# A change to a kernel

A Trainium2 kernel in raw Bass for eight cores. Each change is traced through the code before it is run; then its result is given, and at the end why.

## The inputs

From the reference program:

~~~python
kernel_name = 'mk_prb_d1_jaxref_2048_6394d0'
~~~

The reference program's inputs, by name, type and shape, before any split over the cores:

~~~text
L0_attn_x: float32 [8, 2048, 2048]
L0_attn_Wq: float32 [2048, 2048]
L0_attn_Wk: float32 [2048, 2048]
L0_attn_Wv: float32 [2048, 2048]
L0_attn_Wo: float32 [2048, 2048]
L0_ffn_ln1_w: float32 [2048]
L0_ffn_ln2_w: float32 [2048]
L0_ffn_Wq: float32 [2048, 2048]
L0_ffn_Wk: float32 [2048, 2048]
L0_ffn_Wv: float32 [2048, 2048]
L0_ffn_Wo: float32 [2048, 2048]
L0_ffn_A: float32 [2048, 16]
L0_ffn_B: float32 [16, 8192]
L0_ffn_W_in_base: float32 [8192, 2048]
L0_ffn_W_up_base: float32 [8192, 2048]
L0_ffn_W_down: float32 [2048, 8192]
~~~

## The kernel

This version passes the check below. Parts that the changes do not touch are left out, as marked.

~~~python
import numpy as np
import ml_dtypes
from contextlib import ExitStack
import concourse.bass as bass
import concourse.mybir as mybir
from concourse.bass_utils import run_bass_kernel_spmd
F32 = mybir.dt.float32
BF16 = mybir.dt.bfloat16
U8 = mybir.dt.uint8
AF = mybir.ActivationFunctionType
ALU = mybir.AluOpType
AX = mybir.AxisListType
D = 2048
NT = 2048
H = 16
HD = 128
FF = 8192
NJ = D // 128
NTB = NT // 512
NFC = FF // 128
RSQ_HD = float(1.0 / np.sqrt(HD))
KB = 1024
ONES_PAIR = float(np.array([0x3F803F80], np.uint32).view(np.float32)[0])
def _tile_lhsT(wT, bm=128, bk=128):
    K, M = wT.shape
    return np.ascontiguousarray(
        wT.reshape(K // bk, bk, M // bm, bm).transpose(2, 1, 0, 3).reshape(M // bm, bk, (K // bk) * bm))
def host_prep(inputs):
    f = np.float32
    g = {}
    def t_of(key):
        return np.ascontiguousarray(np.asarray(inputs[key], f).T)
    for nm, key in [("wq1t", "L0_attn_Wq"), ("wk1t", "L0_attn_Wk"), ("wo1t", "L0_attn_Wo"),
                    ("wq2t", "L0_ffn_Wq"), ("wk2t", "L0_ffn_Wk"),
                    ("wint", "L0_ffn_W_in_base"), ("wupt", "L0_ffn_W_up_base"),
                    ("wdnt", "L0_ffn_W_down")]:
        g[nm] = _tile_lhsT(t_of(key))
    g["wv1t"] = _tile_lhsT(t_of("L0_attn_Wv"), bm=256)
    g["wo2t"] = _tile_lhsT(np.asarray(inputs["L0_ffn_Wo"], f))
    g["wv2t"] = np.ascontiguousarray(np.asarray(inputs["L0_ffn_Wv"], f).reshape(H, 128, D))
    A = np.asarray(inputs["L0_ffn_A"], f)
    g["a_t"] = np.ascontiguousarray(A.reshape(NJ, 128, 16).transpose(1, 0, 2).reshape(128, NJ * 16))
    b4 = np.zeros((4, 32, FF), f)
    b4[:, 0:16, :] = np.asarray(inputs["L0_ffn_B"], f)
    g["b_t"] = b4.reshape(128, FF)
    g["ln1t"] = np.ascontiguousarray(np.asarray(inputs["L0_ffn_ln1_w"], f).reshape(NJ, 128).T)
    g["ln2t"] = np.ascontiguousarray(np.asarray(inputs["L0_ffn_ln2_w"], f).reshape(NJ, 128).T)
    half = HD // 2
    theta = 10000.0 ** (-np.arange(half, dtype=np.float64) * 2.0 / HD)
    ang = np.arange(NT, dtype=np.float64)[None, :] * theta[:, None]
    g["ropec"] = np.ascontiguousarray(np.concatenate([np.cos(ang), np.cos(ang)], axis=0).astype(f))
    g["ropes"] = np.ascontiguousarray(np.concatenate([np.sin(ang), -np.sin(ang)], axis=0).astype(f))
    i = np.arange(128)
    g["trim"] = (i[:, None] <= i[None, :]).astype(f).astype(ml_dtypes.bfloat16)
    g["ident"] = np.eye(128, dtype=f).astype(ml_dtypes.bfloat16)
    x = np.asarray(inputs["L0_attn_x"], f)
    xs = [(np.ascontiguousarray(x[c]), np.ascontiguousarray(x[c].T)) for c in range(x.shape[0])]
    return g, xs
class Once:
    def __init__(self, e):
        self.e = e
        self.seen = {}
    def wait_ge(self, sem, value):
        if self.seen.get(sem.name, 0) < value:
            self.e.wait_ge(sem, value)
            self.seen[sem.name] = value
def col0(qb, t):
    return max(0, t - 4 * qb) * 128
class Plan:
    def __init__(self):
        self.tiles = [(h, qb, t) for h in range(H) for qb in range(NTB) for t in range(4 * qb + 4)]
        self.nt = len(self.tiles)
        self.bank, self.prev, self.user = {}, {}, {}
        self.pj, self.rope, self.vev, self.fold, self.xt = {}, {}, {}, {}, {}
        self.ev2, self.nm = {}, {}
        self.ring, self.at = [5, 6, 7], 0
        self.weights = self.weight_order()
        self.slot, self.wval, self.loads = {}, {}, {}
        self.next_load = 0
        self.first_attention()
        self.second_attention()
    def last_tile(self, h):
        return 40 * h + 39
    def weight_order(self):
        o = [("q1", 0), ("k1", 0), ("v1", 0, 0), ("v1", 0, 1)]
        for h in range(H):
            if h + 1 < H:
                o += [("q1", h + 1), ("k1", h + 1)]
                if (h + 1) % 2 == 0:
                    o += [("v1", (h + 1) // 2, 0), ("v1", (h + 1) // 2, 1)]
            for g in ([h - 1] if h else []) + ([h] if h == H - 1 else []):
                o += [("wo2", g), ("wv2", g)]
        o += [("wo1", ic) for ic in range(16)]
        for h in range(H):
            o += [("q2", h), ("k2", h)]
        return o
    def load(self, slot, after=None):
        if self.next_load < len(self.weights):
            name = self.weights[self.next_load]
            self.next_load += 1
            self.slot[name] = slot
            self.wval[name] = 16 * (1 + sum(1 for n in self.loads.values() if n == slot))
            self.loads[name] = slot
            if after is not None:
                self.frees.setdefault(after, []).append(name)
    def take(self, key, bank=None):
        if bank is None:
            bank = self.ring[self.at % len(self.ring)]
            self.at += 1
        self.bank[key] = bank
        self.prev[key] = self.user.get(bank)
        self.user[bank] = key
    def group(self, key):
        self.take(key)
        self.pj[key] = len(self.pj) + 1
        kind = key[0]
        for kinds, table in ((("q", "k"), self.rope), (("v",), self.vev), (("woa", "wva"), self.fold),
                             (("wo1",), self.xt), (("q2", "k2"), self.ev2)):
            if kind in kinds:
                table[key] = len(table) + 1
    def first_attention(self):
        self.frees = {}
        for s in range(4):
            self.load(s)
        for what, key in LN_ORDER:
            if what == "turn":
                for u in range(2):
                    self.take(("turn", key, u), 2 * (key % 2) + u)
            elif what == "first":
                self.group(key)
        for w, key in ((("q1", 0), ("q", 0, 3)), (("k1", 0), ("k", 0, 3)),
                       (("v1", 0, 0), ("v", 0, 7)), (("v1", 0, 1), ("v", 0, 7))):
            self.load(self.slot[w], key)
        self.steps1 = [([], [], []) for _ in range(self.nt + LAG)]
        queue = []
        def pump(budget, out):
            while budget > 0 and queue:
                key, j, cost = queue.pop(0)
                if j == 0:
                    self.group(key)
                out.append((key, j))
                if j == self.length(key) - 1:
                    self.release_first(key)
                budget -= cost
        for i, (pre, mid, post) in enumerate(self.steps1):
            if i < self.nt:
                h, qb, t = self.tiles[i]
                if t == 0 and qb == 0:
                    pump(1e9, pre)
                    if h + 1 < H:
                        queue += self.fill_first(h + 1)
                        rate = (272 if (h + 1) % 2 == 0 else 142) / 40
                    else:
                        rate = 106 / 40
                    for g in ([h - 1] if h else []) + ([h] if h == H - 1 else []):
                        queue += [(("woa", g), j, 0.4) for j in range(NJ)]
                        queue += [(("wva", g), j, 0.4) for j in range(NJ)]
                if i == self.rows_step:
                    for ic in range(3):
                        queue += [(("wo1", ic, 0), j, 1.0) for j in range(H)]
                self.take(("qk", i), i % 2)
            pump(rate * 0.5, mid)
            if i >= LAG:
                h, qb, t = self.tiles[i - LAG]
                if t == 0:
                    self.take(("sv", h, qb), 2 + (h * 4 + qb) % 2)
                    self.take(("dn", h, qb), 4)
            pump(rate * 0.5, post)
        pump(1e9, self.steps1[-1][2])
        self.ring, self.at = list(range(8)), 0
        for ic in range(16):
            for tb in range(1 if ic < 3 else 0, NTB):
                self.group(("wo1", ic, tb))
            self.load(self.slot["wo1", ic], ("wo1", ic, 3))
        for pr in range(8):
            self.take(("vp", pr))
        self.load(4, ("vp", 7))
        self.load(5, ("vp", 7))
    rows_step = 40 * (H - 1) + 4 + 3
    def fill_first(self, h):
        out = [((w, h, tb), j, 1.0) for w in "qk" for tb in range(NTB) for j in range(NJ)]
        if h % 2 == 0:
            out += [(("v", h, pr), j, 0.5) for pr in range(8) for j in range(2 * NJ)]
        return out
    def length(self, key):
        return 2 * NJ if key[0] == "v" else NJ
    def weight_of(self, key):
        return {"q": "q1", "k": "k1", "woa": "wo2", "wva": "wv2"}.get(key[0], key[0]), key[1]
    def release_first(self, key):
        kind = key[0]
        if kind in ("q", "k") and key[2] == 3 or kind in ("woa", "wva"):
            self.load(self.slot[self.weight_of(key)], key)
        if kind == "v" and key[2] == 7:
            for s in range(2):
                self.load(self.slot["v1", key[1] // 2, s], key)
    def second_attention(self):
        self.before2 = []
        self.steps2 = [([], [], []) for _ in range(self.nt + LAG)]
        self.rest2 = [[] for _ in range(self.nt + LAG)]
        queue = self.fill_second(0)
        def pump(budget, out):
            while budget > 0 and queue:
                key, j, cost = queue.pop(0)
                if j == 0 and key[0] in ("q2", "k2"):
                    self.group(key)
                if key[0] == "nm":
                    self.take(key)
                    self.nm[key] = len(self.nm) + 1
                out.append((key, j))
                if key[0] in ("q2", "k2") and key[2] == 3 and j == NJ - 1:
                    self.load(self.slot[key[0], key[1]], key)
                budget -= cost
        pump(1e9, self.before2)
        self.ring = [5, 6, 7]
        loads = adds = 0
        early = [(kind, jc) for jc in range(8) for kind in ("b11", "b22", "hc")]
        late = [(kind, jc) for jc in range(8) for kind in ("he", "b12")]
        for i, (pre, mid, post) in enumerate(self.steps2):
            if i < self.nt:
                h, qb, t = self.tiles[i]
                if t == 0 and qb == 0:
                    pump(1e9, pre)
                    if h + 1 < H:
                        queue += self.fill_second(h + 1)
                if i % 5 == 0 and h < 9:
                    if loads < 64:
                        self.rest2[i].append(("load", loads))
                        loads += 1
                    if loads - adds == 2 or loads == 64 and adds < 64 and self.rest2[i] == []:
                        self.rest2[i].append(("add", adds))
                        adds += 1
                if h == 8 and qb == 1 and t == 0:
                    self.rest2[i].append(("rows", 0))
                if h >= 9 and i % 8 == 0 and early:
                    self.rest2[i].append(("piece", early.pop(0)))
                if h == H - 1 and i % 2 == 1 and late:
                    self.rest2[i].append(("piece", late.pop(0)))
                if i == self.nt - 16:
                    self.rest2[i].append(("sums", 0))
                self.take(("qk2", i), QKB2[i % 3])
            pump(138 / 40 * 0.5, mid)
            if i >= LAG:
                h, qb, t = self.tiles[i - LAG]
                if t == 0:
                    self.take(("sv2", h, qb), 2 + (h * 4 + qb) % 2)
            pump(138 / 40 * 0.5, post)
        pump(1e9, self.steps2[-1][2])
        assert not early and not late and adds == 64 and not queue
    def fill_second(self, h):
        out, pend = [], []
        for w in ("q2", "k2"):
            for tb in range(NTB):
                for j in range(NJ):
                    out.append(((w, h, tb), j, 1.0))
                    if j == 8 and len(pend) > 1:
                        out.append((("nm", h, pend.pop(0)), 0, 1.0))
                pend.append((0 if w == "q2" else 4) + tb)
        out += [(("nm", h, c), 0, 1.0) for c in pend]
        return out + [(("nend", h), 0, 0.0)]
def ffn_jobs():
    for hf in range(2):
        for ch in range(2):
            for p in range(16):
                yield "gate", hf, ch, p
                yield "up", hf, ch, p
            for ic in range(16):
                yield "down", hf, ch, ic
JOBS = list(ffn_jobs())
PAIR_JOBS = [n for n, job in enumerate(JOBS) if job[0] != "down"]
PAIR_NO = {n: k for k, n in enumerate(PAIR_JOBS)}
DOWN_NO = {n: k for k, n in enumerate(n for n, job in enumerate(JOBS) if job[0] == "down")}
NR = 3
def layernorm_order():
    for t in range(NT // 128):
        yield "norm", t
        if t:
            yield from turned(t - 1)
    yield from turned(NT // 128 - 1)
def turned(t):
    yield "turn", t
    if t % 2 == 0 and t:
        yield "first", ("v", 0, t // 2 - 1)
    if t % 4 == 0 and t:
        yield "first", ("q", 0, t // 4 - 1)
    if t % 4 == 1 and t > 1:
        yield "first", ("k", 0, t // 4 - 1)
    if t == NT // 128 - 1:
        yield from [("first", ("v", 0, 7)), ("first", ("q", 0, 3)), ("first", ("k", 0, 3))]
LN_ORDER = list(layernorm_order())
LAG = 3
QKB2 = (0, 1, 4)
SEMS = (
    "tri idn ln1 ln2 rc rs at const x0 x1 x2 x3 x4 x5 w0 w1 w2 w3 w4 w5 "
    "bn bnv std nrm turn rows rowa r0 r1 r2 xn xo0 xo1 xo2 xo3 "
    "pj rope vev fold qk sq pwa pwd msk sv arm rec p0 p1 p2 arep xt xd0 xd1 xd2 xd3 h1 "
    "vpm vpz vp vpe pj2 ev2 qsq nm nr nfd nfa qk2 ex msk2 sv2 rec2 mod rx0 rx1 rb0 rb1 res "
    "rh0 rh1 xi0 xi1 xp0 xp1 xp2 xp3 xp4 xp5 xp6 xp7 h2 m2z bb0 bb1 th ths thl lin m2 "
    "fw0 fw1 fw2 fs fp sn fv sg gu dn ob ob0 ob1 ob2 ob3 ob4 ob5"
).split()
def build():
    nc = bass.Bass("TRN2", target_bir_lowering=False)
    din = {}
    def dram_in(name, shape, dt=F32):
        din[name] = nc.dram_tensor(name, list(shape), dt, kind="ExternalInput").ap()
        return din[name]
    xN = dram_in("xnat", [NT, D])
    xT = dram_in("xt", [D, NT])
    for n, shape in [
        ("wq1t", [16, 128, 2048]), ("wk1t", [16, 128, 2048]), ("wv1t", [8, 128, 4096]),
        ("wo1t", [16, 128, 2048]), ("wq2t", [16, 128, 2048]), ("wk2t", [16, 128, 2048]),
        ("wo2t", [16, 128, 2048]), ("wv2t", [16, 128, 2048]),
        ("wint", [NFC, 128, 2048]), ("wupt", [NFC, 128, 2048]), ("wdnt", [16, 128, 8192]),
        ("a_t", [128, 256]), ("b_t", [128, FF]), ("ln1t", [128, NJ]), ("ln2t", [128, NJ]),
        ("ropec", [128, NT]), ("ropes", [128, NT]),
    ]:
        dram_in(n, shape)
    dram_in("trim", [128, 128], BF16)
    dram_in("ident", [128, 128], BF16)
    outT = nc.dram_tensor("outt", [D, NT], F32, kind="ExternalOutput").ap()
    xn_sp = nc.dram_tensor("xn_sp", [NJ, 128, NT], BF16, kind="Internal").ap()
    rows_sp = nc.dram_tensor("rows_sp", [3, NT], F32, kind="Internal").ap()
    base_sp = nc.dram_tensor("base_sp", [NJ, NTB, 128, 512], F32, kind="Internal").ap()
    th_sp = nc.dram_tensor("th_sp", [16, 1024], F32, kind="Internal").ap()
    def weight_src(name):
        k = name[0]
        if k == "v1":
            return din["wv1t"][name[1]][:, name[2] * 2048:(name[2] + 1) * 2048]
        return din[{"q1": "wq1t", "k1": "wk1t", "wo1": "wo1t", "q2": "wq2t", "k2": "wk2t",
                    "wo2": "wo2t", "wv2": "wv2t"}[k]][name[1]]
    plan = Plan()
    tiles, NTL = plan.tiles, plan.nt
    with ExitStack() as ctx:
        NW = 6
        O_XN, O_AO, O_W = 0, 64 * KB, 128 * KB
        O_C = O_W + NW * 4 * KB
        O_A = O_C + 2 * KB
        O_B = O_A + 32 * KB
        TOTAL = O_B + 21 * KB
        start = (nc.sbuf_base + 31) // 32 * 32
        ctx.enter_context(nc.sbuf_tensor("arena", [128, TOTAL], U8))
        def at(name, cols, dt, off, rows=128):
            return nc.alloc_sbuf_tensor_at(name, [rows, cols], dt, offset=start + off)
        XNALL = at("xn", NJ * 2048, BF16, O_XN)
        XN = [XNALL[:, j * 2048:(j + 1) * 2048] for j in range(NJ)]
        AO = [at(f"ao{j}", 2048, BF16, O_AO + j * 4 * KB) for j in range(H)]
        W = [at(f"w{j}", 2048, BF16, O_W + j * 4 * KB) for j in range(NW)]
        c = O_C
        TRI = at("tri", 128, BF16, c)
        ONES = at("ones", 128, BF16, c + 256)
        AT = at("at", 368, BF16, c + 512)
        LN1 = at("ln1s", NJ, F32, c + 1248)
        LN2 = at("ln2s", NJ, F32, c + 1312)
        WOA = at("woa", 256, BF16, c + 1376)
        NMX = at("nmax", 8, F32, c + 1888)
        NEGB = at("negb", H, F32, c + 1920)
        ROPEC = at("ropec_s", 2048, F32, O_A)
        ROPES = at("ropes_s", 2048, F32, O_A + 8 * KB)
        T1 = [at(f"tr{i}", 512, F32, O_A + (16 + 2 * i) * KB) for i in range(2)]
        V = [at(f"v{i}", 2048, BF16, O_A + (20 + 4 * i) * KB) for i in range(3)]
        K1 = [at(f"k{i}", 2048, BF16, O_B + 4 * i * KB) for i in range(2)]
        S4 = [at(f"sa{i}", 512, BF16, O_B + (8 + i) * KB) for i in range(5)]
        Z = [at(f"z{i}", 512, F32, O_B + (13 + 2 * i) * KB) for i in range(3)]
        ARM = at("arm", 512, F32, O_B + 19 * KB)
        XF = [at(f"xf{i}", 2048, F32, O_AO + 8 * i * KB) for i in range(6)]
        XM = [at(f"xm{i}", 2048, BF16, O_AO + (48 + 4 * i) * KB) for i in range(3)]
        c = O_AO + 60 * KB
        IDENT = at("ident_s", 128, BF16, c)
        BNS = [at(f"bns{i}", 24, F32, c + 256 + 96 * i) for i in range(2)]
        MV = at("mv", 32, F32, c + 448)
        VE = at("ve", 16, F32, c + 576)
        NM = at("nm", 16, F32, c + 640)
        RS = at("rs16", 16, F32, c + 704)
        NB = at("nb16", 16, F32, c + 768)
        MR = at("mr16", 16, F32, c + 832)
        RSH16 = at("rsh16", 16, F32, c + 896)
        Q0 = at("q0", 2048, BF16, O_W + 5 * 4 * KB)
        RSHREP = at("rshrep", 2048, F32, O_A)
        MREP = at("mrep", 2048, F32, O_A + 8 * KB)
        WVA = at("wva", 4096, BF16, O_W + 16 * KB)
        AREP = at("arep", 2048, F32, O_A + 24 * KB)
        XT = [at(f"xt{i}", 512, F32, O_B + 2 * i * KB) for i in range(4)]
        RX = [at(f"rx{i}", 512, F32, O_A + (16 + 2 * i) * KB) for i in range(2)]
        RB = [at(f"rb{i}", 512, F32, O_A + (20 + 2 * i) * KB) for i in range(2)]
        VP = at("vp", 16 * 1024 + 128, BF16, O_AO)
        Q2 = [at(f"qq{i}", 2048, BF16, O_AO + (36 + 4 * i) * KB) for i in range(2)]
        K2 = [at(f"kk{i}", 2048, BF16, O_AO + (44 + 4 * i) * KB) for i in range(2)]
        MOD = at("modn", 2048, F32, O_AO + 56 * KB)
        PT = [at(f"pt{i}", 512, BF16, O_B + i * KB) for i in range(5)]
        QSQ = [at(f"qs{i}", 512, BF16, O_B + (5 + i) * KB) for i in range(2)]
        ARM2 = at("armb", 512, F32, O_B + 7 * KB)
        TMP = at("tmpn", 512, F32, O_B + 16 * KB)
        HB, HD, HE = [at(f"h{n}", 4096, BF16, O_XN + 8 * i * KB) for i, n in enumerate("bde")]
        SUM = [[at(f"s{n}{i}", 1024, BF16, O_XN + (24 + 6 * i + 2 * j) * KB) for j, n in enumerate("abc")]
               for i in range(2)]
        GU = [at(f"gu{i}", 1024, BF16, O_XN + (36 + 2 * i) * KB) for i in range(32)]
        XNP = [at(f"xnp{i}", 512, BF16, O_XN + (56 + i) * KB) for i in range(8)]
        SG = {n: at(f"sg{n}", 512, F32, O_AO + (36 + 2 * i) * KB) for i, n in enumerate(("11", "12", "21", "22"))}
        OB = [at(f"ob{i}", 512, F32, O_AO + (44 + 2 * i) * KB) for i in range(6)]
        R = [at(f"r{i}", 4096, BF16, O_W + 8 * i * KB) for i in range(NR)]
        B11, B22, HA, HC = [at(f"h{n}", 4096, BF16, O_A + 8 * i * KB) for i, n in enumerate(("11", "22", "a", "c"))]
        SN = [{n: at(f"sn{n}{i}", 512, F32, O_B + (6 * i + 2 * j) * KB) for j, n in enumerate("431")}
              for i in range(2)]
        RSH = [[at(f"rh{hf}{i}", 512, F32, O_B + (10 - 2 * hf + 2 * i) * KB) for i in range(2)] for hf in range(2)]
        XNA = [at(f"xna{i}", 512, BF16, O_B + (14 + i) * KB) for i in range(2)]
        XNQ = [at(f"xnq{i}", 512, BF16, O_B + i * KB) for i in range(8)]
        MT = [at("mta", 512, F32, O_B + 16 * KB), at("mtb", 512, F32, O_B + 12 * KB)]
        THL = at("thl", 512, F32, O_B + 14 * KB)
        BB = [at(f"bb{i}", 512, BF16, O_B + (18 + i) * KB) for i in range(2)]
        M2 = at("m2", 512, BF16, O_B + 20 * KB)
        ps = [ctx.enter_context(nc.psum_tensor(f"ps{i}", [128, 512], F32)) for i in range(8)]
        S = {n: ctx.enter_context(nc.semaphore(f"s_{n}")) for n in SEMS}
        block = ctx.enter_context(nc.Block())
        vpv = VP[:, 0:16384].rearrange("p (t h c) -> p t h c", t=16, h=H)
        vp32 = VP[:].bitcast(F32)
        def qtile(h):
            return Q0 if h == 0 else AO[h]
        def vslice(k, h):
            o = (k * H + h) * 64
            return VP[:, o:o + 128]
        def blk(tb):
            return slice(tb * 512, (tb + 1) * 512)
        def arm_no(h, qb):
            return 2 * (4 * h + qb)
        def mod_no(h, qb):
            n = 4 * h + qb
            return n + 1 if h == 0 else 4 + 2 * (n - 4) + 2
        NTT = NT // 128
        def x_done(t):
            return 16 * (t // 6 + 1)
        xnv = XNALL[:].rearrange("p (j t) -> p j t", j=NJ)
        def res_store(ic, tb):
            n = 4 * ic + tb
            return S[f"rb{n % 2}"], 16 * (2 * (n // 2) + 2)
        base_at, count_n = {}, [0, 0, 0, 0]
        n_early = n_late = 0
        for key in plan.xt:
            if key[1] < 3 and key[2] == 0:
                n = n_early % 2
                n_early += 1
            else:
                n = (2 + n_late) % 4
                n_late += 1
            count_n[n] += 16
            base_at[key] = (n, count_n[n])
        def mask_no(i):
            h, qb, t = tiles[i]
            return 16 * h + 4 * qb + t - 4 * qb + 1
        ALL2 = plan.ev2["k2", H - 1, 3]
        LIN = [(6, 7), (4, 5)]
        H2_OPS = (80, 152)
        def banks(job):
            return dict(zip(("11", "21", "12", "22"), range(4) if job[0] == "gate" else range(4, 8)))
        def raw_done(n):
            return 32 * (n // NR + 1)
        def cols(tile, j):
            return tile[:, j * 512:(j + 1) * 512]
        @block.tensor
        def _(e):
            pe = Once(e)
            def bank_free(key):
                old = plan.prev[key]
                if old is None:
                    return
                k = old[0]
                if k == "turn":
                    pe.wait_ge(S["xn"], 2 * old[1] + old[2] + 1)
                elif k in ("q", "k"):
                    pe.wait_ge(S["rope"], 3 * plan.rope[old])
                elif k == "v":
                    pe.wait_ge(S["vev"], 2 * plan.vev[old])
                elif k in ("woa", "wva"):
                    pe.wait_ge(S["fold"], plan.fold[old])
                elif k == "wo1":
                    pe.wait_ge(S["xt"], plan.xt[old])
                elif k == "qk":
                    pe.wait_ge(S["sq"], old[1] + 1)
                elif k == "dn":
                    pe.wait_ge(S["arm"], arm_no(old[1], old[2]) + 1)
                elif k == "sv":
                    pe.wait_ge(S["arm"], arm_no(old[1], old[2]) + 2)
                elif k == "vp":
                    pe.wait_ge(S["vpe"], 2 * old[1] + 2)
                elif k in ("q2", "k2"):
                    pe.wait_ge(S["ev2"], plan.ev2[old])
                elif k == "nm":
                    pe.wait_ge(S["nr"], plan.nm[old])
                elif k == "qk2":
                    pe.wait_ge(S["ex"], old[1] + 1)
                elif k == "sv2":
                    pe.wait_ge(S["mod"], mod_no(old[1], old[2]))
            def weight(name):
                pe.wait_ge(S[f"w{plan.slot[name]}"], plan.wval[name])
                return W[plan.slot[name]]
# ... lines 494 to 540 left out
            def poly_qk(i):
                h, qb, t = tiles[i]
                o = col0(qb, t)
                pe.wait_ge(S["rope"], 3 * max(plan.rope["k", h, t // 4], plan.rope["q", h, qb]))
                bank_free(("qk", i))
                e.matmul(ps[i % 2][:, o:512], K1[h % 2][:, t * 128:(t + 1) * 128],
                         qtile(h)[:, qb * 512 + o:(qb + 1) * 512], start=True, stop=True).then_inc(S["qk"], 1)
            def poly_sv(i):
                h, qb, t = tiles[i]
                o = col0(qb, t)
                sv, first, last = plan.bank["sv", h, qb], t == 0, t == 4 * qb + 3
                s4 = S4[i % 5]
                if t >= 4 * qb:
# ... lines 554 to 558 left out
                pe.wait_ge(S["vev"], 2 * plan.vev["v", h // 2 * 2, 7])
                if first:
                    bank_free(("sv", h, qb))
                e.matmul(ps[sv][:, o:512], V[h % 3][:, t * 128:(t + 1) * 128], s4[:, o:512], start=first, stop=last)
                if first:
                    bank_free(("dn", h, qb))
                e.matmul(ps[4][:, o:512], ONES[:], s4[:, o:512], start=first, stop=last).then_inc(S["sv"], 1)
            for what, key in LN_ORDER:
                if what == "turn":
                    turn(key)
                elif what == "first":
                    for j in range(plan.length(key)):
                        proj(key, j)
            for i, (pre, mid, post) in enumerate(plan.steps1):
                for key, j in pre:
                    proj(key, j)
                if i < NTL:
                    poly_qk(i)
                for key, j in mid:
                    proj(key, j)
                if i >= LAG:
                    poly_sv(i - LAG)
                for key, j in post:
                    proj(key, j)
            for ic in range(16):
                for tb in range(1 if ic < 3 else 0, NTB):
                    for j in range(H):
                        proj(("wo1", ic, tb), j)
# ... lines 587 to 597 left out
            def proj2(key, j):
                if key[0] == "nend":
                    return
                b = plan.bank[key]
                if j == 0:
                    bank_free(key)
                if key[0] == "nm":
                    n = plan.nm[key]
                    pe.wait_ge(S["qsq"], n)
                    e.matmul(ps[b][:], ONES[:], QSQ[(n - 1) % 2][:], start=True, stop=True).then_inc(S["nm"], 1)
                    return
                w = weight((key[0], key[1]))
# ... lines 610 to 614 left out
            def soft_qk(i):
                h, qb, t = tiles[i]
                o = col0(qb, t)
                b = QKB2[i % 3]
                pe.wait_ge(S["ev2"], max(plan.ev2["k2", h, t // 4], plan.ev2["q2", h, qb]))
                bank_free(("qk2", i))
                e.matmul(ps[b][:, o:512], K2[h % 2][:, t * 128:(t + 1) * 128],
                         Q2[h % 2][:, qb * 512 + o:(qb + 1) * 512], start=True, stop=True).then_inc(S["qk2"], 1)
            def soft_sv(i):
                h, qb, t = tiles[i]
                o = col0(qb, t)
                sv, first, last = plan.bank["sv2", h, qb], t == 0, t == 4 * qb + 3
                if t >= 4 * qb:
                    pe.wait_ge(S["msk2"], mask_no(i))
                else:
                    pe.wait_ge(S["ex"], i + 1)
                pe.wait_ge(S["vpe"], 16)
                if first:
                    bank_free(("sv2", h, qb))
                e.matmul(ps[sv][:, o:512], vslice(t, h), PT[i % 5][:, o:512], start=first,
                         stop=last).then_inc(S["sv2"], 1)
            for key, j in plan.before2:
                proj2(key, j)
            for i, (pre, mid, post) in enumerate(plan.steps2):
                for key, j in pre:
                    proj2(key, j)
                if i < NTL:
                    soft_qk(i)
                for key, j in mid:
                    proj2(key, j)
                if i >= LAG:
                    soft_sv(i - LAG)
                for key, j in post:
                    proj2(key, j)
            def lin(hf):
                for i in range(2):
# ... lines 651 to 663 left out
                    m.then_inc(S["lin"], 1)
            def product(bank, lhs, rhs, first):
                for j in range(8):
                    m = e.matmul(ps[bank][:], lhs[:, j * 128:(j + 1) * 128], cols(rhs, j),
                                 start=first and j == 0, stop=j == 7, skip_group_check=not first)
                return m
            def pair(n, job):
# ... lines 671 to 740 left out
        def _(e):
# ... lines 742 to 755 left out
            def turned_copy(t):
                for u in range(2):
                    act.wait_ge(S["turn"], 2 * t + u + 1)
                    p = ps[plan.bank["turn", t, u]][:].bitcast(BF16)
                    e.activation(out=xnv[:, 8 * u:8 * u + 8, t * 128:(t + 1) * 128],
                                 in_=p.rearrange("p (j t) -> p j t", j=8), func=AF.Copy).then_inc(S["xn"], 1)
            def second_std():
                act.wait_ge(S["rows"], 4)
                e.activation(out=RSH16[:], in_=RSH16[:], func=AF.Ln).then_inc(S["rowa"], 1)
                act.wait_ge(S["rowa"], 1)
                e.activation(out=RSH16[:], in_=RSH16[:], func=AF.Exp, scale=-0.5).then_inc(S["rowa"], 1)
# ... lines 767 to 776 left out
            def ends(units):
                for key, j in units:
                    if key[0] == "v" and j == 2 * NJ - 1:
                        v_copy(key)
            def poly_sq(i):
                h, qb, t = tiles[i]
                o = col0(qb, t)
                if i >= 3 and (i - 3) % 2 == 0:
                    act.wait_ge(S["pwa"], (i - 3) // 2 + 1)
                elif i >= 3:
                    act.wait_ge(S["pwd"], (i - 3) // 2 + 1)
                act.wait_ge(S["qk"], i + 1)
                e.activation(out=Z[i % 3][:, o:512], in_=ps[i % 2][:, o:512], func=AF.Square).then_inc(S["sq"], 1)
            def poly_pow(i):
                h, qb, t = tiles[i]
                o = col0(qb, t)
                act.wait_ge(S["sq"], i + 1)
                act.wait_ge(S["sv"], i - 4)
                e.activation(out=S4[i % 5][:, o:512], in_=Z[i % 3][:, o:512], func=AF.Square).then_inc(S["pwa"], 1)
            def poly_rec(h, qb):
                n = arm_no(h, qb)
                act.wait_ge(S["arm"], n + 1)
                e.activation(out=ARM[:], in_=ARM[:], func=AF.Ln).then_inc(S["rec"], 1)
                act.wait_ge(S["rec"], n + 1)
                e.activation(out=ARM[:], in_=ARM[:], func=AF.Exp, scale=-1.0).then_inc(S["rec"], 1)
# ... lines 802 to 808 left out
            second_std()
            for i, (pre, mid, post) in enumerate(plan.steps1):
                ends(pre)
                if i < NTL:
                    poly_sq(i)
                if 1 <= i <= NTL and (i - 1) % 2 == 0:
                    poly_pow(i - 1)
                ends(mid)
                if i >= LAG:
                    h, qb, t = tiles[i - LAG]
                    if t == 4 * qb + 3:
                        poly_rec(h, qb)
                ends(post)
            act.wait_ge(S["vpm"], 1)
            act.wait_ge(S["vpz"], 2)
# ... lines 824 to 829 left out
            def norm_end(h):
                act.wait_ge(S["nfd"], 4 * h + 3)
                e.activation(out=NMX[:, 0:1], in_=NMX[:, 0:1], func=AF.Ln).then_inc(S["nfa"], 1)
                act.wait_ge(S["nfa"], 2 * h + 1)
                e.activation(out=NMX[:, 0:1], in_=NMX[:, 0:1], func=AF.Exp, scale=0.5).then_inc(S["nfa"], 1)
            def ends2(units):
                for key, j in units:
                    if key[0] == "nend":
                        norm_end(key[1])
            def soft_exp(i):
# ... lines 840 to 849 left out
            def soft_rec(h, qb, i):
# ... lines 851 to 859 left out
                e.activation(out=ARM2[0:16, :], in_=ARM2[0:16, :], func=AF.Exp, scale=-1.0).then_inc(S["rec2"], 1)
            ends2(plan.before2)
            for i, (pre, mid, post) in enumerate(plan.steps2):
                ends2(pre)
                if i < NTL:
                    soft_exp(i)
                ends2(mid)
                if i >= LAG:
                    h, qb, t = tiles[i - LAG]
                    if t == 4 * qb + 3:
                        soft_rec(h, qb, i - LAG)
                ends2(post)
            act.wait_ge(S["mod"], mod_no(H - 1, 3))
            e.activation(out=MOD[0:16, :], in_=MOD[0:16, :], func=AF.Tanh).then_inc(S["th"], 1)
            def snap(k, which, bank):
                act.wait_ge(S["fp"], 7 * k + "431".index(which) + 1)
                e.activation(out=SN[k % 2][which][:], in_=ps[bank][:], func=AF.Copy).then_inc(S["sn"], 1)
            def silu(dst, src):
                e.activation(out=dst, in_=src, func=AF.Silu).then_inc(S["sg"], 1)
# ... lines 879 to 904 left out
        def _(e):
# ... lines 906 to 918 left out
            def rows():
                dve.wait_ge(S["std"], 3 * NTT)
                e.tensor_scalar_mul(out=MR[:], in0=NB[:], scalar1=-1.0).then_inc(S["rows"], 1)
                e.tensor_tensor(out=RSH16[:], in0=MV[:].rearrange("p (t c) -> p t c", c=2)[:, :, 1], in1=RS[:],
                                op=ALU.mult).then_inc(S["rows"], 1)
                dve.wait_ge(S["rows"], 2)
                e.tensor_tensor(out=RSH16[:], in0=RSH16[:], in1=RS[:], op=ALU.mult).then_inc(S["rows"], 1)
                dve.wait_ge(S["rows"], 3)
                e.tensor_scalar_add(out=RSH16[:], in0=RSH16[:], scalar1=1e-6).then_inc(S["rows"], 1)
# ... lines 928 to 947 left out
            def fold(key):
                h, p = key[1], ps[plan.bank[key]]
                dve.wait_ge(S["pj"], plan.pj[key])
                if key[0] == "woa":
                    e.tensor_copy(out=WOA[:, h * 16:(h + 1) * 16], in_=p[:, 0:16]).then_inc(S["fold"], 1)
                else:
                    dve.wait_ge(S["qk"], plan.last_tile(0) + 1)
                    e.tensor_copy(out=WVA[:].rearrange("p (j c) -> p j c", j=NJ)[:, :, h * 16:(h + 1) * 16],
                                  in_=p[:, 0:256].rearrange("p (j c) -> p j c", j=NJ)).then_inc(S["fold"], 1)
            def wo1_out(key):
                ic, tb = key[1], key[2]
                n, done = base_at[key]
                dve.wait_ge(S["pj"], plan.pj[key])
                dve.wait_ge(S["p1"], 16)
                dve.wait_ge(S["qk"], plan.last_tile(14) + 1 if n < 2 else NTL)
                dve.wait_ge(S[f"xd{n}"], done - 16)
                e.tensor_tensor(out=XT[n][:], in0=ps[plan.bank[key]][:], in1=MREP[:, blk(tb)],
                                op=ALU.subtract).then_inc(S["xt"], 1)
            def ends(units):
                for key, j in units:
                    if j == plan.length(key) - 1:
                        if key[0] in ("q", "k"):
                            rope(key)
                        elif key[0] in ("woa", "wva"):
                            fold(key)
                        elif key[0] == "wo1":
                            wo1_out(key)
            def poly_pow(i):
                h, qb, t = tiles[i]
                o = col0(qb, t)
                dve.wait_ge(S["sq"], i + 1)
                dve.wait_ge(S["sv"], i - 4)
                e.tensor_tensor(out=S4[i % 5][:, o:512], in0=Z[i % 3][:, o:512], in1=Z[i % 3][:, o:512],
                                op=ALU.mult).then_inc(S["pwd"], 1)
            def poly_out(h, qb, i):
                n = arm_no(h, qb)
                dve.wait_ge(S["sv"], i + 1)
                dve.wait_ge(S["arm"], n)
                e.tensor_scalar_max(out=ARM[:], in0=ps[4][:], scalar1=1e-6).then_inc(S["arm"], 1)
                dve.wait_ge(S["rec"], n + 2)
                e.tensor_tensor(out=AO[h][:, blk(qb)], in0=ps[plan.bank["sv", h, qb]][:], in1=ARM[:],
                                op=ALU.mult).then_inc(S["arm"], 1)
            stats(0)
            for what, key in LN_ORDER:
                if what == "norm" and key + 1 < NTT:
                    stats(key + 1)
                elif what == "first" and key[0] != "v":
                    rope(key)
            rows()
            for i, (pre, mid, post) in enumerate(plan.steps1):
                ends(pre)
                if i == plan.rows_step:
                    dve.wait_ge(S["p2"], 16)
                    e.tensor_scalar_add(out=AREP[:], in0=AREP[:], scalar1=1.0).then_inc(S["arep"], 1)
                if 1 <= i <= NTL and (i - 1) % 2 == 1:
                    poly_pow(i - 1)
                ends(mid)
                if i >= LAG:
                    h, qb, t = tiles[i - LAG]
                    if t == 4 * qb + 3:
                        poly_out(h, qb, i - LAG)
                ends(post)
            for ic in range(16):
                for tb in range(1 if ic < 3 else 0, NTB):
                    wo1_out(("wo1", ic, tb))
                dve.wait_ge(S["p0"], 16)
# ... lines 1014 to 1021 left out
            def q2_out(key):
                which, h, tb = key
                dst = Q2 if which == "q2" else K2
                dve.wait_ge(S["pj2"], plan.ev2[key])
                if h >= 2:
                    dve.wait_ge(S["qk2"], plan.last_tile(h - 2) + 1)
                dve.wait_ge(S["pj"], plan.pj["wo1", 15, 3])
                e.tensor_copy(out=dst[h % 2][:, blk(tb)], in_=ps[plan.bank[key]][:]).then_inc(S["ev2"], 1)
            def norm_max(key):
                h, col = key[1], key[2]
                dve.wait_ge(S["nm"], plan.nm[key])
                dve.wait_ge(S["nfd"], 4 * h)
                e.reduce_max(out=NMX[:, col:col + 1], in_=ps[plan.bank[key]][:], axis=AX.X).then_inc(S["nr"], 1)
# ... lines 1035 to 1044 left out
            def ends2(units):
                for key, j in units:
                    if key[0] in ("q2", "k2") and j == NJ - 1:
                        q2_out(key)
                    elif key[0] == "nm":
                        norm_max(key)
                    elif key[0] == "nend":
                        norm_end(key[1])
            def soft_out(h, qb):
# ... lines 1054 to 1067 left out
            def residual(n):
                r, k, tb = n % 2, n // 2, n % 4
                dve.wait_ge(S[f"rx{r}"], 16 * (k + 1))
                dve.wait_ge(S["arep"], 1)
                e.tensor_tensor(out=RX[r][:], in0=RX[r][:], in1=AREP[:, blk(tb)], op=ALU.mult).then_inc(S["res"], 1)
                dve.wait_ge(S[f"rb{r}"], 16 * (2 * k + 1))
                dve.wait_ge(S["res"], 2 * n + 1)
                e.tensor_tensor(out=RB[r][:], in0=RB[r][:], in1=RX[r][:], op=ALU.add).then_inc(S["res"], 1)
            h2_n = {}
            def scaled(dst, src, jc, hf, i):
                e.scalar_tensor_tensor(out=dst, in0=src, scalar=LN2[:, jc:jc + 1], in1=RSH[hf][i][:], op0=ALU.mult,
                                       op1=ALU.mult).then_inc(S["h2"], 1)
                h2_n["n"] = h2_n.get("n", 0) + 1
            def mixed(dst, a, b, op):
                dve.wait_ge(S["h2"], h2_n["n"])
                e.tensor_tensor(out=dst, in0=a, in1=b, op=op).then_inc(S["h2"], 1)
                h2_n["n"] += 1
# ... lines 1085 to 1104 left out
            def sums(n):
# ... lines 1106 to 1114 left out
                e.tensor_tensor(out=a21, in0=a21, in1=a11, op=ALU.subtract).then_inc(S["fs"], 1)
            ends2(plan.before2)
            n_early = n_late = 0
            for i, (pre, mid, post) in enumerate(plan.steps2):
                ends2(pre)
                for what, n in plan.rest2[i]:
                    if what == "add":
# ... lines 1122 to 1130 left out
                    elif what == "piece":
                        dve.wait_ge(S["pj2"], ALL2)
                        piece(*n, 0, XNP[n_late % 8], S[f"xp{n_late % 8}"], 16 * (n_late // 8 + 1))
                        n_late += 1
                ends2(mid)
                if i >= LAG:
                    h, qb, t = tiles[i - LAG]
                    if t == 4 * qb + 3:
                        soft_out(h, qb)
                ends2(post)
            def lora(hf):
                for i in range(2):
# ... lines 1143 to 1204 left out
            for n, job in enumerate(JOBS):
                if job[0] == "gate" and job[2:] == (0, 0):
                    lora(job[1])
                if n + 1 < len(JOBS) and JOBS[n + 1][0] != "down":
                    sums(n + 1)
                if job[0] != "down":
# ... lines 1211 to 1225 left out
        def _(e):
            gp = Once(e)
            def wload(name):
                slot = plan.slot[name]
                gp.wait_ge(S[f"w{slot}"], plan.wval[name] - 16)
                e.dma_start(out=W[slot][:], in_=weight_src(name)).then_inc(S[f"w{slot}"], 16)
# ... lines 1232 to 1236 left out
            def freed(key):
                for name in plan.frees.get(key, []):
                    gp.wait_ge(S["pj"], plan.pj[key])
                    wload(name)
            def ends(units):
                for key, j in units:
                    if j == plan.length(key) - 1:
                        freed(key)
# ... lines 1245 to 1255 left out
            for key in (("v", 0, 7), ("q", 0, 3), ("k", 0, 3)):
                freed(key)
            for i, (pre, mid, post) in enumerate(plan.steps1):
                ends(pre)
                if 1 <= i <= NTL:
                    h, qb, t = tiles[i - 1]
                    if t >= 4 * qb:
                        poly_mask(i - 1)
                ends(mid)
                ends(post)
            for ic in range(16):
                freed(("wo1", ic, 3))
# ... lines 1268 to 1274 left out
            def square(key):
                which, h, tb = key
                src = (Q2 if which == "q2" else K2)[h % 2][:, blk(tb)]
                n = plan.ev2[key]
                for k in range(4):
                    gp.wait_ge(S[f"xd{k}"], count_n[k])
                gp.wait_ge(S["ev2"], n)
                gp.wait_ge(S["nm"], n - 2)
                e.tensor_tensor(out=QSQ[(n - 1) % 2][:], in0=src, in1=src, op=ALU.mult).then_inc(S["qsq"], 1)
            def ends2(units):
                for key, j in units:
                    if key[0] in ("q2", "k2") and j == NJ - 1:
                        square(key)
                        for name in plan.frees.get(key, []):
                            gp.wait_ge(S["pj2"], plan.ev2[key])
                            wload(name)
            def soft_mask(i):
                h, qb, t = tiles[i]
                o = col0(qb, t)
                pt = PT[i % 5]
                gp.wait_ge(S["ex"], i + 1)
                e.tensor_tensor(out=pt[:, o:o + 128], in0=pt[:, o:o + 128], in1=TRI[:],
                                op=ALU.mult).then_inc(S["msk2"], 1)
            def load_first():
                gp.wait_ge(S["pj2"], ALL2)
                for n in range(NR):
                    for u in range(2):
                        src = din["wint" if JOBS[n][0] == "gate" else "wupt"][2 * JOBS[n][3] + u]
                        e.dma_start(out=R[n][:, u * 2048:(u + 1) * 2048], in_=src).then_inc(S[f"fw{n}"], 16)
            ends2(plan.before2)
            for i, (pre, mid, post) in enumerate(plan.steps2):
                ends2(pre)
                if i == plan.last_tile(H - 2) + 1:
                    load_first()
                if i < NTL:
                    h, qb, t = tiles[i]
                    if t >= 4 * qb:
                        soft_mask(i)
                ends2(mid)
                ends2(post)
            def load_b(g):
                if g >= 2:
                    gp.wait_ge(S["fp"], 7 * (4 * (g - 2) + 3))
                gp.wait_ge(S[f"bb{g % 2}"], 16 * (g // 2))
                hg = g % 16
                e.dma_start(out=BB[g % 2][:], in_=din["b_t"][:, hg * 512:(hg + 1) * 512]).then_inc(S[f"bb{g % 2}"], 16)
# ... lines 1321 to 1340 left out
            for n, job in enumerate(JOBS):
                if n + NR < len(JOBS):
                    load_job(n + NR)
                if job[0] == "gate" and job[3] % 2 == 1:
# ... lines 1345 to 1348 left out
        def _(e):
            sp = Once(e)
            def load_x(t):
                if t >= 6:
                    sp.wait_ge(S["nrm"], t - 5)
                    sp.wait_ge(S[f"x{t % 6}"], x_done(t - 6))
                e.dma_start(out=XF[t % 6][:], in_=xN[t * 128:(t + 1) * 128, :]).then_inc(S[f"x{t % 6}"], 16)
# ... lines 1356 to 1376 left out
            def xn_out(tb):
                sp.wait_ge(S["xn"], 8 * (tb + 1))
                for jc in range(NJ):
                    r = jc % 4
                    sp.wait_ge(S[f"xo{r}"], 16 * (4 * tb + jc // 4))
                    e.dma_start(out=xn_sp[jc][:, blk(tb)], in_=XN[jc][:, blk(tb)]).then_inc(S[f"xo{r}"], 16)
            for tb in range(NTB):
                xn_out(tb)
            rows_out()
            def load_rows():
                sp.wait_ge(S["rope"], 3 * plan.rope["k", H - 1, 3])
                for r in range(3):
                    sp.wait_ge(S[f"r{r}"], 16)
                e.dma_start(out=RSHREP[:], in_=rows_sp[2].partition_broadcast(128)).then_inc(S["p0"], 16)
                e.dma_start(out=MREP[:], in_=rows_sp[1].partition_broadcast(128)).then_inc(S["p1"], 16)
                sp.wait_ge(S["sv"], plan.last_tile(14) + 1)
                e.dma_start(out=AREP[:], in_=rows_sp[0].partition_broadcast(128)).then_inc(S["p2"], 16)
            def base_out(key):
                n, done = base_at[key]
                sp.wait_ge(S["xt"], plan.xt[key])
                sp.wait_ge(S[f"xd{n}"], done - 16)
                e.dma_start(out=base_sp[key[1], key[2]], in_=XT[n][:]).then_inc(S[f"xd{n}"], 16)
            for i, (pre, mid, post) in enumerate(plan.steps1):
                if i == plan.rows_step:
                    load_rows()
                for key, j in pre + mid + post:
                    if key[0] == "wo1" and j == H - 1:
                        base_out(key)
            for ic in range(16):
                for tb in range(1 if ic < 3 else 0, NTB):
                    base_out(("wo1", ic, tb))
            def residual_load(n):
                ic, tb, r, k = n // 4, n % 4, n % 2, n // 2
                sp.wait_ge(S[f"rb{r}"], 16 * 2 * k)
                sp.wait_ge(S["sv"], NTL)
                sp.wait_ge(S[f"rx{r}"], 16 * k)
                e.dma_start(out=RX[r][:], in_=xT[ic * 128:(ic + 1) * 128, blk(tb)]).then_inc(S[f"rx{r}"], 16)
                q, done = base_at["wo1", ic, tb]
                sp.wait_ge(S[f"xd{q}"], done)
                e.dma_start(out=RB[r][:], in_=base_sp[ic, tb]).then_inc(S[f"rb{r}"], 16)
            def residual_store(n):
                r = n % 2
                sp.wait_ge(S["res"], 2 * n + 2)
                sp.wait_ge(S[f"rb{r}"], 16 * (2 * (n // 2) + 1))
                e.dma_start(out=base_sp[n // 4, n % 4], in_=RB[r][:]).then_inc(S[f"rb{r}"], 16)
# ... lines 1422 to 1432 left out
            def load_piece(kind, j, hf, dst, sem, before):
                jc = j if kind in ("b11", "b12") else 8 + j
                tb = 2 * hf + (kind in ("b22", "b12"))
                sp.wait_ge(sem, before)
                e.dma_start(out=dst[:], in_=xn_sp[jc][:, blk(tb)]).then_inc(sem, 16)
            def h2_count(pieces):
                return sum({"b11": 1, "b22": 2, "b12": 3, "hce": 3}.get(kind, 2) for kind, j in pieces)
            done = []
            n_early = n_late = 0
            for i in range(NTL):
                for what, n in plan.rest2[i]:
# ... lines 1444 to 1449 left out
                    elif what == "piece" and n[0] in ("b11", "b22", "hc"):
# ... lines 1451 to 1455 left out
                        load_piece(*n, 0, XNA[r], S[f"xi{r}"], 16 * (n_early // 2))
                        done.append(n)
                        n_early += 1
                    elif what == "piece":
# ... lines 1460 to 1463 left out
                        load_piece(*n, 0, XNP[r], S[f"xp{r}"], 16 * (n_late // 8))
                        done.append(n)
                        n_late += 1
            sp.wait_ge(S["th"], 1)
# ... lines 1468 to 1479 left out
            def store_block(m):
                part, ic, i = m // 32, m % 32 // 2, m % 2
                tb = 2 * (part // 2) + i
                sp.wait_ge(S["ob"], m + 1)
                sp.wait_ge(S[f"ob{m % 6}"], 16 * (2 * (m // 6) + 1))
                dst = outT[ic * 128:(ic + 1) * 128, blk(tb)] if part % 2 else base_sp[ic, tb]
                e.dma_start(out=dst, in_=OB[m % 6][:]).then_inc(S[f"ob{m % 6}"], 16)
# ... lines 1487 to 1511 left out
            for r in range(6):
                sp.wait_ge(S[f"ob{r}"], 16 * 2 * len(range(r, 128, 6)))
    return nc
def kernel(**inputs):
    g, xs = host_prep(inputs)
    nc = build()
    in_maps = []
    for c in range(8):
        m = dict(g)
        m["xnat"], m["xt"] = xs[c]
        in_maps.append(m)
    res = run_bass_kernel_spmd(nc, in_maps, core_ids=list(range(8)))
    outs = [np.ascontiguousarray(np.asarray(r["outt"], np.float32).T) for r in res.results]
    return np.stack(outs)
~~~

## The check

Each version is built for the chip and then run in the instruction-level simulator with its race detector on. The run must end, and the outputs must be finite and agree with the reference within bounds. A version can fail by a data race, a semaphore race, a deadlock, NaN or inf, wrong values, a read of memory that it has not written, or a refusal by the build. The simulator fills memory that was never written with NaN and refuses most reads of bytes that still belong to an earlier tile.

## Change 1, to the kernel above

~~~diff
--- before.py
+++ after.py
@@ -197,10 +197,15 @@
         self.before2 = []
         self.steps2 = [([], [], []) for _ in range(self.nt + LAG)]
         self.rest2 = [[] for _ in range(self.nt + LAG)]
-        queue = self.fill_second(0)
+        queue = self.fill_second()
+        ended, due = [-1], [0.0]
         def pump(budget, out):
-            while budget > 0 and queue:
+            due[0] += budget
+            while due[0] > 0 and queue:
                 key, j, cost = queue.pop(0)
+                due[0] -= cost
+                if key[0] == "nend":
+                    ended[0] = key[1]
                 if j == 0 and key[0] in ("q2", "k2"):
                     self.group(key)
                 if key[0] == "nm":
@@ -209,8 +214,10 @@
                 out.append((key, j))
                 if key[0] in ("q2", "k2") and key[2] == 3 and j == NJ - 1:
                     self.load(self.slot[key[0], key[1]], key)
-                budget -= cost
-        pump(1e9, self.before2)
+        while ended[0] < 0:
+            pump(1, self.before2)
+        pump(LEAD2, self.before2)
+        due[0] = 0.0
         self.ring = [5, 6, 7]
         loads = adds = 0
         early = [(kind, jc) for jc in range(8) for kind in ("b11", "b22", "hc")]
@@ -218,10 +225,8 @@
         for i, (pre, mid, post) in enumerate(self.steps2):
             if i < self.nt:
                 h, qb, t = self.tiles[i]
-                if t == 0 and qb == 0:
-                    pump(1e9, pre)
-                    if h + 1 < H:
-                        queue += self.fill_second(h + 1)
+                while ended[0] < h:
+                    pump(1, pre)
                 if i % 5 == 0 and h < 9:
                     if loads < 64:
                         self.rest2[i].append(("load", loads))
@@ -238,25 +243,28 @@
                 if i == self.nt - 16:
                     self.rest2[i].append(("sums", 0))
                 self.take(("qk2", i), QKB2[i % 3])
-            pump(138 / 40 * 0.5, mid)
+            pump(136 / 40 * 0.5, mid)
             if i >= LAG:
                 h, qb, t = self.tiles[i - LAG]
                 if t == 0:
                     self.take(("sv2", h, qb), 2 + (h * 4 + qb) % 2)
-            pump(138 / 40 * 0.5, post)
+            pump(136 / 40 * 0.5, post)
         pump(1e9, self.steps2[-1][2])
         assert not early and not late and adds == 64 and not queue
-    def fill_second(self, h):
+    def fill_second(self):
         out, pend = [], []
-        for w in ("q2", "k2"):
-            for tb in range(NTB):
-                for j in range(NJ):
-                    out.append(((w, h, tb), j, 1.0))
-                    if j == 8 and len(pend) > 1:
-                        out.append((("nm", h, pend.pop(0)), 0, 1.0))
-                pend.append((0 if w == "q2" else 4) + tb)
-        out += [(("nm", h, c), 0, 1.0) for c in pend]
-        return out + [(("nend", h), 0, 0.0)]
+        for h in range(H):
+            for w in ("q2", "k2"):
+                for tb in range(NTB):
+                    for j in range(NJ):
+                        out.append(((w, h, tb), j, 1.0))
+                        first = w == "q2" and tb == 0
+                        if first and j in (1, 6) and pend or not first and j == 8 and len(pend) > 1:
+                            out.append((pend.pop(0), 0, 1.0))
+                            if first and j == 6:
+                                out.append((("nend", h - 1), 0, 0.0))
+                    pend.append(("nm", h, (0 if w == "q2" else 4) + tb))
+        return out + [(key, 0, 1.0) for key in pend] + [(("nend", H - 1), 0, 0.0)]
 def ffn_jobs():
     for hf in range(2):
         for ch in range(2):
@@ -289,6 +297,7 @@
 LN_ORDER = list(layernorm_order())
 LAG = 3
 QKB2 = (0, 1, 4)
+LEAD2 = 8
 SEMS = (
     "tri idn ln1 ln2 rc rs at const x0 x1 x2 x3 x4 x5 w0 w1 w2 w3 w4 w5 "
     "bn bnv std nrm turn rows rowa r0 r1 r2 xn xo0 xo1 xo2 xo3 "
~~~

### Trace

1. Hunks in order.
 - Queue setup: `fill_second()` is built once for all heads; `ended` and `due` are new lists.
 - `pump`: budget is carried over in `due`, and `ended[0]` records the head of the last `nend`.
 - Before the loop: pump until `nend` of head 0, then `pump(LEAD2, ...)`, then `due[0] = 0.0`. This affects the `before2` units and their banks from the eight-bank ring.
 - Head start: `while ended[0] < h: pump(1, pre)` replaces draining the queue.
 - Rate 138 becomes 136 per 40 tiles.
 - `fill_second`: the last two `nm` and the `nend` of a head move into the first q2 block of the next head.
 - `LEAD2 = 8`.
 Touched by order only: Q2, K2, QSQ, NMX, NEGB, W slots, PSUM banks, and `pj2 ev2 qsq nm nr nfd nfa qk2`.

2. Contents of the queue. Head 0, q2 block 0: `pend` is empty, so no `nm`. Block 1 has one pending, so none. Blocks 2 to 7 each pop one at j=8, which leaves two. Head 1, block 0: one pops at j=1, one at j=6, then `("nend", 0)`. After that `pend` is empty, and block 0 is appended. Every later head costs 2+128+6 = 136. The tail adds two `nm` and `("nend", 15)`. That gives 128 `nm` and 16 `nend`, in the same order as the groups, so `plan.nm` of group n is n and equals `plan.ev2`.

3. Where does `before2` stop? Does a group stay open when the ring shrinks? Each `pump(1)` pops one unit of cost 1 and leaves due at 0. After the `nm` at j=6, the next call pops `nend` at cost 0 with due still 1, so j=7 follows. `pump(8)` then pops j=8..15. Block `("q2",1,0)` ends exactly there, 18 units into head 1. No group spans the change to `self.ring = [5, 6, 7]`. Any later user of banks 0 to 4 finds its predecessor in `prev`, and `bank_free` has branches for `q2`, `k2`, `nm`, `vp` and `wo1`.

4. Does the lead overwrite Q2 in use or deadlock? Each step adds 3.4, so 40 steps add 136 and each head starts 18 units into the next. `("q2",h+2,0)` lands in `Q2[h%2]`, and its copy waits `qk2 >= last_tile(h)+1` = 40h+40. Its j=15 is unit 136 of the 40 steps. At step 40h+39 the running sum is 132.6 before mid, 134.3 after mid (135 units popped), 136 after post. So j=15 comes in post, after `soft_qk(40h+39)` on PE. The vector engine therefore waits for a matmul already ahead on PE. A rounding excess could add one unit in post, but cannot bring unit 136 into mid. The margin is narrow, but it holds for h=0, a middle h and h=13.

5. Does the Q2/K2 rewrite race with `square` of head h? PE waited `qsq` for each `nm` of head h, and those come before `nend(h)`, hence before tile 40h (unit 127 of the earlier head's 40 steps, about step 37). `qk2` at 40h+40 is incremented later by PE, so the copy is ordered after the squares. The reads by `soft_qk` are covered by the same wait.

6. QSQ has two slots: `gp.wait_ge(S["nm"], n - 2)`. Can Pool wait for an `nm` that PE reaches only later? For an ordinary block n, `nm` n-2 is popped at j=8 of that block, before its square. For a head's first block, n-2 and n-1 are popped at j=1 and j=6. For the second block n+1, its need, n-1, is already popped. Block 2 pops the first block. For head 0 blocks 0 and 1 need values at most 0. No square precedes its release.

7. PE waits for `qsq`: can Pool be stuck behind `soft_mask(i)`? That waits `ex` i+1, from an exp whose matmul `soft_qk(i)` precedes the mid units. Pool runs the mask before `ends2(mid)`, so the orders match. No cycle arises from these lines.

8. Three-bank ring in the first block: the group takes a, the two `nm` take b and c, and the next group takes a again. Is that a collision or a cycle? The open block never gets its own bank back while open. The next group's `bank_free` waits `ev2` of the block just ended; step 4 shows that copy can run. It is a stall only. Vector work before it, such as `soft_out`, follows the same step order, and tile 40h+36 is not the last of its block.

9. NMX has one set of columns. Could `norm_max` of the next head overwrite it before `norm_end`? The next head's first `nm` comes at j=8 of its third block, after `nend` at j=6 of the first. It waits `nfd` at 4*h, with h its own head. The scalar side waits `nfd` 4h+3. The vector half of `norm_end` is partly left out; its place in the order is the same on both engines, since both scan the same lists. PE ignores `nend` by `return`.

10. NEGB for head h is needed at tile 40h. `nend(h)` was emitted about step 40h-3, so the `while ended[0] < h` loop never fires in the plan: ended is 0 at i=0, and 1 by i=40. The waits in `soft_exp` are left out.

11. Weights. Groups keep the order q2 h, k2 h, so `load` hands out slots in the same sequence. `("q2",1)` is in the first six loads, available to `before2`. `frees` is keyed on block 3, and Pool tests the same keys at j=15 with `pj2` at `plan.ev2[key]`.

12. End of the queue. At step 560 the queue is 18 units into head 15; 118 units and two `nm` remain, 120 at 3.4 per step, so empty by about step 595. `due` then grows unused. `load_first` at step 600 rewrites the W area only after `pj2` reaches `ALL2`, all groups being ahead on PE. The late pieces also wait `ALL2` on the vector engine. `assert ... not queue` holds.

13. `before2` now writes `Q2[1]` block 0 early: the copy waits `S["pj"]` for `("wo1",15,3)`, so AO's readers are finished. QSQ over the old O_B buffers is guarded by the `xd` waits in `square`.

14. No failing place was found. The riskiest access is the copy of `("q2",h+2,0)` into `Q2[h%2]`, closed by `dve.wait_ge(S["qk2"], plan.last_tile(h - 2) + 1)` together with unit 136 falling in post. Residual risk lies in the omitted halves of `norm_end` and `soft_exp`. The forecast is that the check will be passed.

Verdict before the run: it passes the check (chance of passing: 88 in 100).

### Result

The version passed the check. It also gave the right result on a Trainium2 chip.

## Why change 1 passed

A near version deadlocked:

~~~text
DeadlockException: Deadlock detected!
simulate(): machine quiescent with 5 timeline(s) still parked — deadlock:
  Core 0: PE waits for DVE, DVE waits for PE.
  Core 0: PE is stuck at I-10602 (EventSemaphore, just before kernel.py:618): s_ev2 (Sem162) is 16 and must be >= 17. DVE I-38002 (TensorCopy, kernel.py:1036) would add 1, but comes 1 instruction after I-38001, where DVE is stuck; 111 more instructions would add to it.
  Core 0: DVE is stuck at I-38001 (EventSemaphore, just before kernel.py:1036): s_qk2 (Sem168) is 33 and must be >= 40. PE I-10609 (Matmult, kernel.py:628) would add 1, but comes 7 instructions after I-10602, where PE is stuck; 606 more instructions would add to it.
[cut]
~~~

From that version to this one:

~~~diff
--- before.py
+++ after.py
@@ -199,8 +199,10 @@
         self.rest2 = [[] for _ in range(self.nt + LAG)]
         queue = self.fill_second()
-        ended = [-1]
+        ended, due = [-1], [0.0]
         def pump(budget, out):
-            while budget > 0 and queue:
+            due[0] += budget
+            while due[0] > 0 and queue:
                 key, j, cost = queue.pop(0)
+                due[0] -= cost
                 if key[0] == "nend":
                     ended[0] = key[1]
@@ -213,8 +215,8 @@
                 if key[0] in ("q2", "k2") and key[2] == 3 and j == NJ - 1:
                     self.load(self.slot[key[0], key[1]], key)
-                budget -= cost
         while ended[0] < 0:
             pump(1, self.before2)
         pump(LEAD2, self.before2)
+        due[0] = 0.0
         self.ring = [5, 6, 7]
         loads = adds = 0
@@ -258,7 +260,7 @@
                         out.append(((w, h, tb), j, 1.0))
                         first = w == "q2" and tb == 0
-                        if first and j in (4, 12) and pend or not first and j == 8 and len(pend) > 1:
+                        if first and j in (1, 6) and pend or not first and j == 8 and len(pend) > 1:
                             out.append((pend.pop(0), 0, 1.0))
-                            if first and j == 12:
+                            if first and j == 6:
                                 out.append((("nend", h - 1), 0, 0.0))
                     pend.append(("nm", h, (0 if w == "q2" else 4) + tb))
@@ -296,5 +298,5 @@
 LAG = 3
 QKB2 = (0, 1, 4)
-LEAD2 = 10
+LEAD2 = 8
 SEMS = (
     "tri idn ln1 ln2 rc rs at const x0 x1 x2 x3 x4 x5 w0 w1 w2 w3 w4 w5 "
~~~

The riskiest place is the copy of `("q2", h+2, 0)` into `Q2[h%2]`. It waits until the running count `qk2` covers the last score matmul of the head two back (`plan.last_tile(h - 2) + 1` in `q2_out`, whose `h` is the head being written), while PE soon needs that copy itself: with `self.ring = [5, 6, 7]` the group takes one bank, the two `nm` the other two, and the next group the first again, so `bank_free` waits `ev2`.

Two things keep it right: `due` carries the remainder, and the lead is 18 units. The block's j=15 is then unit 136 of 40 steps at 3.4, popped in post of the last step, after PE has issued tile 39; the next group's wait comes later.

The near version shows the alternative. `pump(1.7)` without carry pops two units, so four a step. `nend` at j=12 plus `LEAD2 = 10` gave a lead of 26 units. `("q2",2,0)` ended at unit 128, in step 31, and `("q2",2,1)` asked for the same bank in mid of step 32, when 33 score matmuls were out. This matches the message: PE needs `s_ev2` 17, the vector engine needs `s_qk2` 40 and sees 33. The pair is printed in the message. The PE wait is that of `bank_free`: its call at `j == 0` in `proj2` and its `q2`/`k2` branch are both printed, and only the lines of `proj2` after `w = weight(...)` are left out. Rule: a cyclic wait between in-order engines, from the code and the message.

The trace in hindsight. The forecast was right. Step 4 decided it, with step 8: unit 136 falls in post of step 39 (134.3 after mid, 135 units popped; 136 after post), so the copy's `qk2` wait for 40 is met. Recounting agrees with the near run, whose faster pacing met the same wait at 33. Steps 9, 10 and 14 rest in part on the left-out halves of `norm_end` and `soft_exp`; step 7 rests on the unprinted exp. The pass settles these for this build, and the chip run gave the right result.

To carry over. When projection units for a later head are paced into another head's steps, count the real units per step, rounding included. Check that the copy overwriting a double buffer, and the PSUM bank reuse behind it, come after the last matmul reading the old contents.
